# A change to a kernel

A Trainium2 kernel in raw Bass. Each change is traced through the code before it is run; then its result is given, and at the end why.

## The inputs

From the reference program:

~~~python
kernel_name = 'mk_sandwich_d2_jaxref_r8_8b0e7a'
~~~

The reference program's inputs, by name, type and shape:

~~~text
L0_attn_hidden_states: float32 [8, 256, 128]
L0_attn_Wq: float32 [128, 128]
L0_attn_bq: float32 [128]
L0_attn_Wqa: float32 [128, 16]
L0_attn_bqa: float32 [16]
L0_attn_Wk: float32 [128, 128]
L0_attn_bk: float32 [128]
L0_attn_Wka: float32 [128, 16]
L0_attn_bka: float32 [16]
L0_attn_Wt: float32 [128, 128]
L0_attn_bt: float32 [128]
L0_ffn_Wqkv: float32 [6, 128, 3072]
L0_ffn_q_scale: float32 [6, 64]
L0_ffn_k_scale: float32 [6, 64]
L0_ffn_Wo: float32 [6, 1024, 128]
L0_ffn_ln_g: float32 [6, 128]
L0_ffn_ln_b: float32 [6, 128]
L0_ffn_W1: float32 [6, 128, 682]
L0_ffn_b1: float32 [6, 682]
L0_ffn_W2: float32 [6, 341, 128]
L0_ffn_b2: float32 [6, 128]
L1_attn_W_left: float32 [256, 128]
L1_attn_conv_w: float32 [256, 1, 4]
L1_attn_conv_b: float32 [256]
L1_attn_W_delta: float32 [256, 256]
L1_attn_b_delta: float32 [256]
L1_attn_W_B: float32 [16, 256]
L1_attn_W_C: float32 [16, 256]
L1_attn_A_log: float32 [16]
L1_attn_W_right: float32 [256, 128]
L1_attn_ln_g: float32 [256]
L1_attn_ln_b: float32 [256]
L1_attn_W_out: float32 [128, 256]
L1_ffn_gate_w: float32 [128, 8]
L1_ffn_w1: float32 [8, 128, 512]
L1_ffn_w2: float32 [8, 512, 128]
~~~

## The kernel

This version passes the check below. Parts that the changes do not touch are left out, as marked.

~~~python
from contextlib import ExitStack
import numpy as np
import concourse.bass as bass
from concourse import mybir
F32 = mybir.dt.float32
ALU = mybir.AluOpType
ACT = mybir.ActivationFunctionType
AX = mybir.AxisListType
B, S, C = 8, 256, 128
T = B * S
CH = 512
NCH = T // CH
H0, DH0 = 16, 8
DEPTH, HEADS, DH, WIN = 6, 16, 64, 32
INNER = HEADS * DH
NP = HEADS // 2
UNIT = 512
NU = T // UNIT
# ... lines 19 to 21 left out
NEG = -3.0e37
# ... lines 23 to 26 left out
def view(buf, col, *pattern, p0=0, rows=128):
    a = buf[p0:p0 + rows, 0:1]
    return bass.AP(a.tensor, a.offset + col, [[a.ap[0][0], rows]] + [list(x) for x in pattern])
class Pool:
# ... lines 31 to 34 left out
    def __exit__(self, *e):
        self.mem.close()
        with self.nc.Block() as block:
            quarter = (len(self.used) + 3) // 4
            for k, engine in enumerate((block.sync, block.scalar, block.vector, block.gpsimd)):
# ... lines 40 to 44 left out
    def sb(self, name, cols, rows=128):
        return self.mem.enter_context(self.nc.sbuf_tensor(name, [rows, cols], F32))
    def banks(self, name):
        return [self.mem.enter_context(self.nc.psum_tensor(f"{name}{i}", [128, CH], F32)) for i in range(8)]
# ... lines 49 to 51 left out
class Norm:
# ... lines 53 to 70 left out
    def root(self, act, bank, eps, c):
# ... lines 72 to 74 left out
        act.activation(self.q[:, self.cols(c)], self.q[:, self.cols(c)], ACT.Exp, scale=-0.5).then_inc(self.rs, 1)
    def scale(self, dve, dst, c):
# ... lines 77 to 95 left out
    def vector_scale(self, dve, dst, add_to=None, added=None):
        for c in range(NCH):
            if add_to is not None and c:
                self.add(dve, dst, add_to, added, c - 1)
            self.scale(dve, dst, c)
# ... lines 101 to 103 left out
    for to, of in pairs:
        eng.dma_start(to, of).then_inc(sem, 16)
    return 16 * len(pairs)
def additive_attention(nc, io, x, con):
    scale = 1.0 / float(np.sqrt(DH0))
    with Pool(nc) as m:
# ... lines 110 to 112 left out
        sbias = m.sb("a_sbias", 2, rows=H0)
        h, q, k = m.sb("a_h", T), m.sb("a_q", T), m.sb("a_k", T)
        w = m.sb("a_w", T, rows=H0)
        mx, low, sm = (m.sb(f"a_{n}", B, rows=H0) for n in ("max", "low", "sum"))
        sb = m.sb("a_sb", 2, rows=H0)
# ... lines 118 to 120 left out
        bank = m.banks("a_bank")
# ... lines 122 to 124 left out
        s_score, s_max, s_low, s_exp, s_wide = (m.sem(f"a_{n}") for n in ("score", "max", "low", "exp", "wide"))
        s_mqk, s_wv, s_tmm, s_y, s_x = (m.sem(f"a_{n}") for n in ("mqk", "wv", "tmm", "y", "x"))
# ... lines 127 to 131 left out
        block = m.mem.enter_context(nc.Block())
        @block.sync
        def _(sp):
            load(sp, s_load, pairs)
        @block.tensor
# ... lines 137 to 160 left out
        @block.scalar
        def _(act):
# ... lines 163 to 171 left out
            for turn in range(2):
                for b in range(B):
                    if b % 2 == 0:
                        act.wait_ge(s_low, turn * NCH + b // 2 + 2)
                    act.activation(w[:, b * S:b * S + S], bank[b // 2][0:H0, (b % 2) * S:(b % 2) * S + S], ACT.Exp,
                                   scale=scale, bias=low[:, b:b + 1], accum_out=sm[:, b:b + 1]).then_inc(s_exp, 1)
            for b in range(B):
                if b % 2 == 0:
                    act.wait_ge(s_pooled, NCH + b // 2 + 1)
                act.activation(h[:, b * S:(b + 1) * S], q[:, b * S:(b + 1) * S], ACT.Copy,
                               scale=pool_k[:, b:b + 1]).then_inc(s_wv, 1)
            n2.scalar(act, bank, con.eps)
        @block.vector
        def _(dve):
# ... lines 186 to 188 left out
            dve.tensor_scalar(sb[:, :], sbias[:, :], scale, None, ALU.mult).then_inc(s_low, 1)
            dve.wait_ge(s_low, 1)
            for turn, (src, pooled) in enumerate(((q, pool_q), (k, pool_k))):
                for c in range(NCH):
                    two, n = slice(2 * c, 2 * c + 2), turn * NCH + c
                    dve.wait_ge(s_score, n + 1)
                    dve.tensor_reduce(mx[:, two], view(bank[c], 0, [S, 2], [1, S], rows=H0), AX.X, ALU.max).then_inc(s_max, 1)
                    dve.wait_ge(s_max, 2 * n + 1)
                    dve.tensor_scalar(mx[:, two], mx[:, two], sbias[:, turn:turn + 1], -scale, ALU.add,
# ... lines 198 to 200 left out
                for c in range(NCH):
# ... lines 202 to 208 left out
                    dve.tensor_reduce(raw[:, two], view(prod, c * CH, [S, 2], [1, S]), AX.X, ALU.add).then_inc(s_prod, 1)
# ... lines 210 to 212 left out
                    if turn == 0:
                        dve.wait_ge(s_k, c + 1)
                        for b in (2 * c, 2 * c + 1):
                            dve.tensor_scalar(k[:, b * S:(b + 1) * S], k[:, b * S:(b + 1) * S], pool_q[:, b:b + 1],
# ... lines 217 to 225 left out
def need(eng, sem, value):
    if not isinstance(value, int) or value > 0:
        eng.wait_ge(sem, value)
def local_attention(nc, io, x, con):
    NI = DEPTH * NU
    LAST = NI - 1
    with Pool(nc) as m:
        y = m.sb("y_t", T)
        ps = m.mem.enter_context(nc.psum_tensor("f_ps", [128, 8 * CH], F32))
        wq, wk, wv, wo = (m.sb(f"f_{n}", INNER) for n in ("wq", "wk", "wv", "wo"))
# ... lines 236 to 238 left out
        base_c, base_s = m.sb("f_basec", 2 * S), m.sb("f_bases", 2 * S)
        tab_c, tab_s = m.sb("f_tabc", 2 * S), m.sb("f_tabs", 2 * S)
# ... lines 241 to 244 left out
        xs = m.sb("f_xs", UNIT)
        v = m.sb("f_v", 8 * CH)
        raw, sq, shuf, rot, rn = (m.sb(f"f_{n}", 2 * UNIT) for n in ("raw", "sq", "shuf", "rot", "rn"))
        KOFF = UNIT + WIN
        qk = [m.sb(f"f_qk{b}", KOFF + UNIT) for b in range(2)]
        s = [m.sb(f"f_s{b}", UNIT) for b in range(2)]
        mx, sm, rc = m.sb("f_max", 8), m.sb("f_sum", 8), m.sb("f_rcp", 8)
        ptz = m.sb("f_ptz", 8 * 96)
        o = m.sb("f_o", NP * UNIT)
        xs2, cen, sq2, xn = (m.sb(f"f_{n}", UNIT) for n in ("xs2", "cen", "sq2", "xn"))
        gate, hid = m.sb("f_gate", 3 * UNIT), m.sb("f_hid", 3 * UNIT)
        sem = {n: m.sem("f_" + n) for n in (
            "const wv0 wv1 wqk0 wqk1 wo w1 w2 zero xs v_mm v a_mm raw sq n_mm ln rn shuf turned straight rot qk s_mm max "
            "shift exp sum rcp p t_mm ptz pv_mm o wo_mm y1 xs2 mean cen sq2 var ln2 rs2 scaled xn g_mm gelu h_mm hid "
            "w2_mm y2 fcol tab seen ahead").split()}
        bank = lambda k, n=1: view(ps, k * CH, *([[CH, n]] if n > 1 else []), [1, CH])
# ... lines 261 to 280 left out
        consts = [(cols[:, :], io["f_cols"]), (base_c[:, :], io["k_cos"]), (base_s[:, :], io["k_sin"]),
                  (same_head[:, :], io["k_same"]), (ident[:, :], io["k_ident"]), (mask[:, :], io["k_mask"]),
                  (halves[:, :], io["k_halves"])]
        n_const = 16 * len(consts)
        def weights(sp, r, t):
            for k, half in enumerate((slice(0, CH), slice(CH, INNER))):
                need(sp, sem["a_mm"], t * 8 - (4 if k == 0 else 0))
                sp.dma_start(wq[:, half], io["f_wq"][r][:, half]).then_inc(sem[f"wqk{k}"], 16)
                sp.dma_start(wk[:, half], io["f_wk"][r][:, half]).then_inc(sem[f"wqk{k}"], 16)
                need(sp, sem["v_mm"], t * 8 - (4 if k == 0 else 0))
                sp.dma_start(wv[:, half], io["f_wv"][r][:, half]).then_inc(sem[f"wv{k}"], 16)
# ... lines 292 to 297 left out
        n1 = Norm(m, con, "f_ln1", (o, o[:, T:2 * T]))
        n1_banks = [bank(k) for k in range(8)]
        n2 = Norm(m, con, "f_ln2", (v, v[:, T:2 * T]))
        body = ExitStack()
        block = body.enter_context(nc.Block())
        @block.sync
        def _(sp):
            load(sp, sem["const"], consts)
            weights(sp, 0, 0)
            with sp.Fori(1, DEPTH) as r:
                weights(sp, r, r * NU)
        @block.tensor
        def _(pe):
            def gather(sm_, value):
                if not isinstance(value, int) or value > 0:
                    pe.wait_ge(sm_, value)
                    pe.sem_inc(sem["seen"], 1)
            def values(i, q):
                need(pe, sem["xs"], i + 1)
                need(pe, sem[f"wv{q // 4}"], (i // NU) * 16 + 16)
                need(pe, sem["v"], i * 8 + q)
                if q == 7:
                    need(pe, sem["ln2"], i)
                if q == 0:
                    need(pe, sem["gelu"], i * 3 - 6 + 1 + G0)
# ... lines 323 to 330 stand in the diff
                need(pe, sem["xs"], i + 1)
                need(pe, sem[f"wqk{j // 4}"], (i // NU) * 32 + 32)
                if j == 0:
                    need(pe, sem["gelu"], i * 3 - 6 + 3 + G0)
                need(pe, sem["ln"], i * 8 + j)
                pe.matmul(bank(0), wq[:, 128 * j:128 * j + 128], xs[:, :], start=True, stop=True)
                pe.matmul(bank(1), wk[:, 128 * j:128 * j + 128], xs[:, :], start=True, stop=True).then_inc(sem["a_mm"], 1)
            def norms(i, j):
                need(pe, sem["sq"], i * 8 + j + 1)
                pe.matmul(bank(0), same_head[:, :], sq[:, 0:UNIT], start=True, stop=True)
                pe.matmul(bank(1), same_head[:, :], sq[:, UNIT:], start=True, stop=True).then_inc(sem["n_mm"], 1)
            def scores(i, j):
                gather(sem["qk"], i * 8 + j + 1)
                gather(sem["p"], i * 8 + j)
                if isinstance(i, int) and i + j == 0:
                    pe.wait_ge(n1.out, n1.n + NCH)
                    pe.sem_inc(sem["seen"], 1)
                    pe.wait_ge(sem["zero"], 2)
                    pe.sem_inc(sem["seen"], 1)
                t = qk[j % 2]
# ... lines 351 to 367 stand in the diff
            def mix(i, j):
                gather(sem["ptz"], i * 8 + j + 1)
# ... lines 370 to 382 stand in the diff
                if lo == 0:
                    need(pe, sem["wo"], (i // NU) * 16 + 16)
                    need(pe, sem["y2"], i + Y0)
                for j in range(lo, hi):
                    mm = pe.matmul(bank(3), wo[:, 128 * j:128 * j + 128], o[:, UNIT * j:UNIT * j + UNIT],
                                   start=(j == 0), stop=(j == NP - 1))
                if hi == NP:
                    mm.then_inc(sem["wo_mm"], 1)
            def mean(i):
                need(pe, sem["xs2"], i + 1)
                pe.matmul(bank(3), con.ones[:, :], xs2[:, :], start=True, stop=True).then_inc(sem["mean"], 1)
            def variance(i, run):
                need(pe, sem["sq2"], i + 1)
                if run:
                    need(pe, sem["v"], i * 8 + 8 + 7)
                pe.matmul(bank(2), con.ones[:, :], sq2[:, :], start=True, stop=True).then_inc(sem["var"], 1)
            def gate_mm(i, f):
                if f == 0:
                    need(pe, sem["xn"], i + 1)
                    need(pe, sem["w1"], (i // NU) * 16 + 16)
                f0, n = FB[f]
                pe.matmul(view(ps, GBANK[f] * CH, [1, CH], rows=n), w1[:, DI + f0:DI + f0 + n], xn[:, :],
                          start=True, stop=True).then_inc(sem["g_mm"], 1)
            def hid_mm(i, f):
                if f:
                    need(pe, sem["hid"], i * 3 + f + H0_)
                f0, n = FB[f]
                pe.matmul(view(ps, 3 * CH, [1, CH], rows=n), w1[:, f0:f0 + n], xn[:, :],
                          start=True, stop=True).then_inc(sem["h_mm"], 1)
            def w2_mm(i):
                need(pe, sem["w2"], (i // NU) * 16 + 16)
                need(pe, sem["hid"], i * 3 + 3 + H0_)
                for f, (f0, n) in enumerate(FB):
                    mm = pe.matmul(bank(3), w2[0:n, f * C:f * C + C], hid[0:n, f * UNIT:f * UNIT + UNIT],
                                   start=(f == 0), stop=(f == 2))
                mm.then_inc(sem["w2_mm"], 1)
            def slot(i, j, run, more, before):
                k = i - 1
                has, u, a = (run, i, j + 2) if j < 6 else (more, i + 1, j - 6)
                had1, u1, b1 = (run, i, j - 1) if j >= 1 else (before, k, 7)
# ... lines 423 to 444 stand in the diff
                    mean(k)
                if before and j == 6:
                    hid_mm(k, 1)
                if before and j == 7:
                    hid_mm(k, 2)
                if had1:
                    turn(u1, b1)
                if has:
                    norms(u, a)
                if before and j == 4:
                    variance(k, run)
                if before and j == 5:
                    if run:
                        need(pe, sem["v"], i * 8 + 8)
                    gate_mm(k, 0)
                    hid_mm(k, 0)
                if before and j == 7:
                    w2_mm(k)
            n1.tensor(pe, con.ones, n1_banks, x)
            pe.wait_ge(sem["const"], n_const)
            pe.wait_ge(sem["zero"], 1)
            def behind(j):
                if j == 6:
                    n2.var_mm(pe, con.ones, n2_bank[0], 0)
                if j == 7:
                    n2.var_mm(pe, con.ones, n2_bank[1], 1)
                for c in {2: range(3), 7: range(3, 4)}.get(j, ()):
                    pe.wait_ge(sem["y2"], ended(c))
                    n2.mean_mm(pe, con.ones, n2_bank[c], y, c)
                if j == 7:
                    n2.var_mm(pe, con.ones, n2_bank[2], 2)
                    n2.var_mm(pe, con.ones, n2_bank[3], 3)
            iterations(pe, slot, behind)
        @block.scalar
        def _(act):
            def value_copy(i, q):
                need(act, sem["v_mm"], i * 8 + q + 1)
                if q % 4 == 0:
                    need(act, sem["pv_mm"], i * 8 - 4 + q)
                act.activation(view(v, 2 * (q % 4) * CH + 256 * (q // 4), [CH, 2], [1, 256]),
                               view(ps, 2 * CH, [256, 2], [1, 256]), ACT.Copy).then_inc(sem["v"], 1)
            def raw_copy(i, j):
                need(act, sem["a_mm"], i * 8 + j + 1)
                need(act, sem["shuf"], i * 8 + j)
                need(act, sem["straight"], i * 8 + j)
                act.activation(view(raw, 0, [UNIT, 2], [1, UNIT]), bank(0, 2), ACT.Copy).then_inc(sem["raw"], 1)
                need(act, sem["raw"], i * 8 + j + 1)
                need(act, sem["n_mm"], i * 8 + j)
                act.activation(sq[:, :], raw[:, :], ACT.Square).then_inc(sem["sq"], 1)
            def inverse_norm(i, j):
                need(act, sem["n_mm"], i * 8 + j + 1)
                need(act, sem["qk"], i * 8 + j)
                act.activation(view(rn, 0, [UNIT, 2], [1, UNIT]), bank(0, 2), ACT.Ln, scale=float(2.0 ** 20)).then_inc(sem["ln"], 1)
                need(act, sem["ln"], i * 8 + j + 1)
                act.activation(rn[:, :], rn[:, :], ACT.Exp, scale=-0.5, bias=con.lift).then_inc(sem["rn"], 1)
            def spread(i, j):
                need(act, sem["t_mm"], i * 8 + j + 1)
                need(act, sem["pv_mm"], i * 8 + j)
                act.activation(view(ptz, 32, [96, 8], [1, 32]), view(ps, 6 * CH + 32, [64, 8], [1, 32]), ACT.Copy)
                act.activation(view(ptz, 0, [96, 8], [1, 32]), view(ps, 6 * CH, [64, 8], [1, 32]), ACT.Copy,
                               scale=halves[:, 0:1])
                act.activation(view(ptz, 64, [96, 7], [1, 32]), view(ps, 6 * CH + 64, [64, 7], [1, 32]), ACT.Copy,
                               scale=halves[:, 1:2]).then_inc(sem["ptz"], 1)
            def out_copy(i, j):
# ... lines 509 to 515 stand in the diff
                act.activation(gate[0:n, f * UNIT:f * UNIT + UNIT], view(ps, GBANK[f] * CH, [1, CH], rows=n),
                               ACT.Gelu, bias=fcol[0:n, 5 + f:6 + f]).then_inc(sem["gelu"], 1)
            def slot(i, j, run, more, before):
                k = i - 1
                has, u, a = (run, i, j + 2) if j < 6 else (more, i + 1, j - 6)
                had1, u1, b1 = (run, i, j - 1) if j >= 1 else (before, k, 7)
                had2, u2, b2 = (run, i, j - 2) if j >= 2 else (before, k, j + 6)
                if j == 0:
                    nc.scalar.preload_act_table_set(ACT_SET)
                if before and j == 6:
# ... lines 526 to 549 stand in the diff
                    inverse_norm(u, a)
                if before and j == 4:
                    need(act, sem["var"], k + 1)
                    act.activation(sq2[:, :], bank(2), ACT.Ln, bias=con.eps).then_inc(sem["ln2"], 1)
                    need(act, sem["ln2"], k + 1)
                    act.activation(sq2[:, :], sq2[:, :], ACT.Exp, scale=-0.5).then_inc(sem["rs2"], 1)
                if before and j == 5:
                    gelu(k, 0)
            nc.scalar.preload_act_table_set(ACT_SET)
            n1.scalar(act, n1_banks, con.eps)
            act.wait_ge(sem["const"], n_const)
            def behind(j):
                if j == 5:
                    for c in range(3):
                        n2.square(act, c)
                if j == 6:
                    n2.root(act, n2_bank[0], con.eps, 0)
                if j == 7:
                    n2.root(act, n2_bank[1], con.eps, 1)
                    n2.square(act, 3)
                    n2.root(act, n2_bank[2], con.eps, 2)
                    n2.root(act, n2_bank[3], con.eps, 3)
            iterations(act, slot, behind)
        @block.gpsimd
        def _(pool):
            def straight(i, j):
# ... lines 576 to 578 left out
                pool.tensor_tensor(view(rot, 0, [S, 4], [1, S]), view(raw, 0, [S, 4], [1, S]),
                                   view(tab_c, 0, [S, 2], [0, 2], [1, S]), ALU.mult).then_inc(sem["straight"], 1)
# ... lines 581 to 583 left out
            def slot(i, j, run, more, before):
                has, u, a = (run, i, j + 2) if j < 6 else (more, i + 1, j - 6)
                if has:
                    straight(u, a)
            iterations(pool, slot, lambda j: None)
        @block.vector
        def _(dve):
            def shift_in(to, unit, done):
                dve.tensor_scalar(to[0:64, :], y[0:64, bass.ds(unit * UNIT, UNIT)], 1.0, None, ALU.mult)
                for b in range(2):
                    mm = dve.tensor_scalar(to[64:128, b * S + 1:b * S + S], y[64:128, bass.ds(unit * UNIT + b * S, S - 1)],
                                           1.0, None, ALU.mult)
                mm.then_inc(done, 1)
            def tables(i):
                need(dve, sem["straight"], i * 8)
                need(dve, sem["turned"], i * 8)
                for k in range(2):
                    for tab, base, n in ((tab_c, base_c, 0), (tab_s, base_s, 1)):
                        ins = dve.tensor_scalar(tab[:, k * S:k * S + S], base[:, k * S:k * S + S],
                                                cols[:, bass.ds((i // NU) * 13 + (2 * k + n), 1)], None, ALU.mult)
                ins.then_inc(sem["tab"], 1)
            def rotate(i, j):
                need(dve, sem["raw"], i * 8 + j + 1)
                need(dve, sem["rot"], i * 8 + j)
                dve.sem_inc(sem["ahead"], 1)
                dve.stream_shuffle(shuf[:, :], raw[:, :], [(p + 16) % 32 for p in range(32)]).then_inc(sem["shuf"], 1)
                need(dve, sem["shuf"], i * 8 + j + 1)
                need(dve, sem["tab"], i + 1)
                dve.tensor_tensor(view(shuf, 0, [S, 4], [1, S]), view(shuf, 0, [S, 4], [1, S]),
                                  view(tab_s, 0, [S, 2], [0, 2], [1, S]), ALU.mult).then_inc(sem["turned"], 1)
            def normalise(i, j):
                need(dve, sem["rot"], i * 8 + j + 1)
                need(dve, sem["rn"], i * 8 + j + 1)
                dve.scalar_tensor_tensor(out=view(qk[j % 2], 0, [KOFF, 2], [1, UNIT]), in0=view(rn, 0, [UNIT, 2], [1, UNIT]),
                                         scalar=1e12, in1=view(rot, 0, [UNIT, 2], [1, UNIT]),
                                         op0=ALU.min, op1=ALU.mult).then_inc(sem["qk"], 1)
            def soft_a(i, j):
                t = s[j % 2]
                need(dve, sem["s_mm"], i * 8 + j + 1)
                dve.tensor_reduce(view(mx, 0, [4, 2], [1, 4]), view(ps, 4 * CH, [CH, 2], [64, 4], [1, 64]), AX.X,
                                  ALU.max).then_inc(sem["max"], 1)
                need(dve, sem["max"], i * 8 + j + 1)
                need(dve, sem["t_mm"], i * 8 + j - 1)
                dve.tensor_tensor(view(t, 0, [64, 2], [128, 4], [1, 64]), view(ps, 4 * CH, [CH, 2], [64, 4], [1, 64]),
                                  view(mx, 0, [4, 2], [1, 4], [0, 64]), ALU.subtract).then_inc(sem["shift"], 1)
            def soft_b(i, j):
                t = s[j % 2]
                need(dve, sem["exp"], i * 8 + j + 1)
                dve.tensor_reduce(view(sm, 0, [4, 2], [1, 4]), view(ps, 4 * CH, [CH, 2], [64, 4], [1, 64]), AX.X,
                                  ALU.add).then_inc(sem["sum"], 1)
                need(dve, sem["sum"], i * 8 + j + 1)
                dve.reciprocal(rc[:, :], sm[:, :]).then_inc(sem["rcp"], 1)
                need(dve, sem["rcp"], i * 8 + j + 1)
                dve.tensor_tensor(view(t, 0, [64, 2], [128, 4], [1, 64]), view(ps, 4 * CH, [CH, 2], [64, 4], [1, 64]),
                                  view(rc, 0, [4, 2], [1, 4], [0, 64]), ALU.mult).then_inc(sem["p"], 1)
            def hidden(i, f):
                n = FB[f][1]
                need(dve, sem["h_mm"], i * 3 + f + 1)
                need(dve, sem["gelu"], i * 3 + f + 1 + G0)
                dve.scalar_tensor_tensor(out=hid[0:n, f * UNIT:f * UNIT + UNIT], in0=view(ps, 3 * CH, [1, CH], rows=n),
                                         scalar=fcol[0:n, 2 + f:3 + f], in1=gate[0:n, f * UNIT:f * UNIT + UNIT],
                                         op0=ALU.add, op1=ALU.mult).then_inc(sem["hid"], 1)
            def slot(i, j, run, more, before):
                k = i - 1
                has, u, a = (run, i, j + 2) if j < 6 else (more, i + 1, j - 6)
                next1, u1, a1 = (run, i, j + 1) if j < 7 else (more, i + 1, 0)
                ycol = y[:, bass.ds((k % NU) * UNIT, UNIT)] if before else None
                if run:
                    soft_a(i, j)
                if before and j == 6:
                    hidden(k, 0)
                if before and j == 7:
                    hidden(k, 2)
                if next1:
                    normalise(u1, a1)
                if j == 6 and more:
                    tables(i + 1)
                if before and j == 6:
                    hidden(k, 1)
                if run:
                    soft_b(i, j)
                if has:
# ... lines 666 to 685 left out
                if j == 5 and more:
# ... lines 687 to 689 left out
                    shift_in(xs, (i + 1) % NU, sem["xs"])
# ... lines 691 to 693 left out
            for t in (xs, xs2):
                dve.memset(view(t, 0, [S, 2], [1, 1], p0=64, rows=64), 0.0)
            for t in qk:
                mm = dve.memset(t[:, UNIT:KOFF], 0.0)
# ... lines 698 to 705 left out
            def behind(j):
                for c in {3: range(3), 7: range(3, 4)}.get(j, ()):
                    n2.centre(dve, n2_bank[c], y, c)
                for c in range(NCH if j == 7 else 0):
                    n2.scale(dve, n2_out, c)
# ... lines 711 to 713 left out
def state_space(nc, io, x, con):
    BF16 = mybir.dt.bfloat16
    K = DN // 128
    with Pool(nc) as m:
        ps = m.mem.enter_context(nc.psum_tensor("s_ps", [128, 8 * CH], F32))
# ... lines 719 to 725 left out
        bc, res = m.sb("s_bc", T, rows=32), m.sb("s_res", T, rows=32)
# ... lines 727 to 732 left out
        bank = lambda k, n=1, rows=128: view(ps, k * CH, [1, n * CH], rows=rows)
        sem = {n: m.sem("s_" + n) for n in (
            "load pick left_mm left conv xl right_mm gate dpre_mm dpre dabs dexp dlog bc_mm bc split "
            "a_in a0 a1 a2 zero dx fin b_mm c_mm c_in decay drive scan prod acc gated mean cen sq var lv rstd nrm aff o_mm o").split()}
# ... lines 737 to 747 left out
        block = body.enter_context(nc.Block())
        part = lambda k, c: slice(k * T + c * CH, k * T + c * CH + CH)
        H = T // 2
        @block.sync
        def _(sp):
            load(sp, sem["load"], loads)
        @block.tensor
        def _(pe):
# ... lines 756 to 769 left out
            for c in range(NCH):
# ... lines 771 to 782 left out
                for r in range(K):
                    mm = pe.matmul(bank(6 + c % 2, rows=32), wbc[:, 32 * r:32 * r + 32], xl[:, part(r, c)],
# ... lines 785 to 801 left out
            def add(i, par, first=False):
                pe.wait_ge(sem["prod"], i + 1)
                for c in range(2):
                    mm = pe.matmul(bank(YB + c), ident[:, :], prod[par][:, c * CH:c * CH + CH],
                                   start=first, stop=True, skip_group_check=True)
# ... lines 807 to 813 left out
            for b, (h, k) in enumerate(BLOCKS):
# ... lines 815 to 820 left out
                add(base, 0, first=True)
# ... lines 822 to 856 left out
        @block.scalar
        def _(act):
# ... lines 859 to 862 left out
            def delta_in(c):
# ... lines 864 to 868 left out
                act.activation(bc[:, c * CH:c * CH + CH], bank(6 + c % 2, rows=32), ACT.Copy).then_inc(sem["bc"], 1)
# ... lines 870 to 875 left out
            for c in range(NCH):
                for k in range(K):
                    act.wait_ge(sem["left_mm"], 2 * c + k + 1)
                    act.activation(left[:, part(k, c)], bank(2 * (c % 2) + k), ACT.Copy).then_inc(sem["left"], 1)
# ... lines 880 to 889 left out
            act.activation(ae[:, :], ae[:, :], ACT.Exp, scale=-1.0).then_inc(sem["a1"], 1)
            act.wait_ge(sem["a1"], 1)
            act.activation(al[:, :], ae[:, :], ACT.Ln, bias=1.0).then_inc(sem["a2"], 1)
            def soft(h):
                for k in range(K):
                    a = slice(k * T + h * H, k * T + h * H + H)
                    act.wait_ge(sem["dabs"], 2 * K * (h + 1))
                    act.activation(left[:, a], left[:, a], ACT.Exp, scale=-1.0).then_inc(sem["dexp"], 1)
# ... lines 898 to 905 left out
            def step(h, k, i, n, par):
                need(act, sem["scan"], i)
                act.activation(view(ps, DB * CH + 1, [S, B // 2], [1, S - 1]),
                               view(delta, k * T + h * H + 1, [S, B // 2], [1, S - 1]),
                               ACT.Exp, scale=aneg[:, bass.ds(n, 1)]).then_inc(sem["decay"], 1)
                act.wait_ge(sem["c_mm"], i + 1)
                need(act, sem["prod"], i - 1)
                act.activation(view(cs[par], 0, [1, H]), view(ps, CB * CH, [1, H]), ACT.Copy).then_inc(sem["c_in"], 1)
# ... lines 914 to 927 left out
            def affine(c):
                for k in range(K):
                    act.wait_ge(sem["nrm"], K * c + k + 1)
                    act.activation(ysum[:, part(k, c)], ysum[:, part(k, c)], ACT.Identity, scale=cols[:, 8 * k + 6:8 * k + 7],
                                   bias=cols[:, 8 * k + 7:8 * k + 8]).then_inc(sem["aff"], 1)
            for c in range(NCH):
# ... lines 934 to 937 left out
                act.activation(z[:, a], z[:, a], ACT.Exp, scale=-0.5).then_inc(sem["rstd"], 1)
# ... lines 939 to 941 left out
            for c in range(NCH):
                act.wait_ge(sem["o_mm"], c + 1)
                act.activation(z[:, c * CH:c * CH + CH], bank(4 + c), ACT.Copy).then_inc(sem["o"], 1)
            last.scalar(act, n1_banks, con.eps)
        @block.gpsimd
# ... lines 947 to 959 left out
        @block.vector
        def _(dve):
# ... lines 962 to 964 left out
            for c in range(NCH):
                for k in range(K):
                    tap = lambda t: cols[:, 8 * k + t:8 * k + t + 1]
                    at, n = k * T + c * CH, 8 * c + 4 * k
# ... lines 969 to 971 left out
                    for s in range(1, 4):
                        dve.wait_ge(sem["conv"], n + s)
                        dve.scalar_tensor_tensor(out=view(delta, at + s, [S, 2], [1, S - s]),
                                                 in0=view(left, at, [S, 2], [1, S - s]), scalar=tap(3 - s),
                                                 in1=view(delta, at + s, [S, 2], [1, S - s]),
# ... lines 977 to 1014 left out
            dve.memset(view(ps, DB * CH, [S, B // 2], [1, 1]), 0.0).then_inc(sem["zero"], 1)
            dve.wait_ge(sem["zero"], 1)
            def drive(h, k, i, par):
                dve.wait_ge(sem["b_mm"], i + 1)
                need(dve, sem["prod"], i - 1)
                dve.tensor_tensor(st[par][:, :], dx[:, k * T + h * H:k * T + h * H + H], view(ps, BB * CH, [1, H]),
                                  ALU.mult).then_inc(sem["drive"], 1)
            def scan(i, par):
                dve.wait_ge(sem["drive"], i + 1)
                dve.wait_ge(sem["decay"], i + 1)
                dve.tensor_tensor_scan(st[par][:, :], view(ps, DB * CH, [1, H]), st[par][:, :], 0.0, ALU.mult,
                                       ALU.add).then_inc(sem["scan"], 1)
            def gated(b):
# ... lines 1028 to 1030 left out
                dve.tensor_tensor(ysum[:, a], gate[:, a], view(ps, YB * CH, [1, H]), ALU.mult).then_inc(sem["gated"], 1)
# ... lines 1032 to 1064 left out
def experts(nc, io, x, con):
    BE, HB = B * E8, HID // 128
    with Pool(nc) as m:
        ps = m.mem.enter_context(nc.psum_tensor("e_ps", [128, 8 * CH], F32))
# ... lines 1069 to 1072 left out
        row, mark, slot = (m.sb(f"e_{n}", S, rows=BE) for n in ("row", "mark", "slot"))
        zero_row = m.sb("e_zero", S, rows=BE)
        top = m.sb("e_top", 8, rows=BE)
        hot, hotp = ([m.sb(f"e_{n}{b}", 2 * 1024) for b in range(2)] for n in ("hot", "hotp"))
        back = m.sb("e_back", 4 * B * S)
# ... lines 1078 to 1081 left out
        bank = lambda k, n=CH, col=0, rows=128: view(ps, k * CH + col, [1, n], rows=rows)
        load_s, w_s = m.sem("e_load"), [m.sem(f"e_weights{b}") for b in range(2)]
        names = ("score max sub exp sum rcp prob zn_mm zn row_mm row top strike mark count slot back_mm sn hot gather xin "
                 "weigh turn_mm back h_mm h y_mm y out_mm out").split()
        sem = {n: m.sem("e_" + n) for n in names}
# ... lines 1087 to 1095 left out
        block = body.enter_context(nc.Block())
        @block.sync
# ... lines 1098 to 1105 left out
        @block.tensor
        def _(pe):
# ... lines 1108 to 1110 left out
            for half in range(2):
                for b in range(B):
                    mm = pe.matmul(bank(0, E8, half * BE + b * E8), z[:, (2 * b + half) * 128:(2 * b + half) * 128 + 128],
# ... lines 1114 to 1120 left out
            for half in range(2):
                mm = pe.transpose(bank(5, 128, 128 * half, rows=BE), pn[:, BE * half:BE * half + BE], ident[:, :])
            mm.then_inc(sem["row_mm"], 1)
            pe.wait_ge(sem["slot"], 2)
            for half in range(2):
                mm = pe.transpose(bank(6, BE, BE * half), slot[:, 128 * half:128 * half + 128], ident[0:BE, 0:BE])
            mm.then_inc(sem["back_mm"], 1)
            def gather(g):
                pe.wait_ge(sem["hot"], 2 * g + 2)
                for b in (2 * g, 2 * g + 1):
# ... lines 1131 to 1134 left out
                    for half in range(2):
                        t = 2 * b + half
                        at = half * 1024 + (b % 2) * CH
                        mm = pe.matmul(bank(b % 2), zn[:, 128 * t:128 * t + 128], hot[g % 2][:, at:at + CH],
                                       start=(half == 0), stop=(half == 1))
                    mm.then_inc(sem["gather"], 1)
            def turn(g):
                pe.wait_ge(sem["weigh"], 2 * g + 2)
                for q in range(4):
                    if g:
                        pe.wait_ge(sem["back"], 4 * (g - 1) + q + 1)
                    for p in range(2):
                        for half in range(2):
                            at = half * 1024 + (2 * q + p) * 128
                            mm = pe.transpose(bank(2 + q, 128, p * S + half * 128), hotp[g % 2][:, at:at + 128], ident[:, :])
# ... lines 1150 to 1157 left out
            with pe.Fori(0, E8 // 2) as g:
                for b in range(2):
# ... lines 1160 to 1165 left out
                    for k in range(HB):
                        pe.wait_ge(sem["h"], (g * 2 + b + 1) * HB + k + 1)
                        for q in range(4):
                            mm = pe.matmul(bank(4 + b, 128, 128 * q), h[b][:, k * CH + 128 * q:k * CH + 128 * q + 128],
                                           w2[b][:, 128 * k:128 * k + 128], start=(k == 0 and q == 0), stop=(k == HB - 1),
                                           skip_group_check=True)
                    mm.then_inc(sem["y_mm"], 1)
            pe.wait_ge(sem["y"], E8 + 2)
            for b in range(B):
                for p in range(E8 // 2):
                    at = p * 1024 + (b % 2) * CH + (b // 2) * 128
                    mm = pe.matmul(bank(b // 2, S, (b % 2) * S), yout[:, at:at + 128],
                                   back[:, (b * 4 + p) * S:(b * 4 + p) * S + S], start=(p == 0), stop=(p == 3))
# ... lines 1179 to 1185 left out
        @block.scalar
        def _(act):
# ... lines 1188 to 1190 left out
            act.activation(pn[:, :], pn[:, :], ACT.Exp).then_inc(sem["exp"], 1)
            for n in range(4):
                act.wait_ge(sem["zn_mm"], n + 1)
                act.activation(zn[:, n * CH:n * CH + CH], bank(1 + n), ACT.Copy).then_inc(sem["zn"], 1)
            def back_copy(g):
                for q in range(4):
                    act.wait_ge(sem["turn_mm"], 4 * g + q + 1)
                    act.activation(back[:, (g * E8 + 2 * q) * S:(g * E8 + 2 * q + 2) * S], bank(2 + q),
                                   ACT.Copy).then_inc(sem["back"], 1)
            for g in range(4):
                for b in (2 * g, 2 * g + 1):
                    act.wait_ge(sem["gather"], b + 1)
                    act.activation(view(xin, b * CAP, [CH, E8], [1, CAP]), view(ps, (b % 2) * CH, [CAP, E8], [1, CAP]),
                                   ACT.Copy).then_inc(sem["xin"], 1)
# ... lines 1205 to 1213 left out
            for n in range(4):
                act.wait_ge(sem["out_mm"], n + 1)
                act.activation(z[:, n * CH:n * CH + CH], bank(n), ACT.Copy).then_inc(sem["out"], 1)
            nc.scalar.preload_act_table_set(ACT_SET)
            n2.scalar(act, n2_banks, con.eps)
        @block.gpsimd
        def _(pool):
            for g in range(4):
                for half in range(2):
                    pool.wait_ge(sem["hot"], 2 * g + half + 1)
                    if g >= 2:
                        pool.wait_ge(sem["turn_mm"], 4 * (g - 1))
                    pool.tensor_tensor(view(hotp[g % 2], half * 1024, [CAP, 16], [1, CAP]),
                                       view(hot[g % 2], half * 1024, [CAP, 16], [1, CAP]),
                                       view(pn, half * BE + 2 * g * E8, [1, 16], [0, CAP]), ALU.mult).then_inc(sem["weigh"], 1)
        @block.vector
        def _(dve):
# ... lines 1231 to 1237 left out
            dve.tensor_reduce(mx[:, :], view(ps, 0, [E8, 16], [1, E8]), AX.X, ALU.max).then_inc(sem["max"], 1)
            dve.wait_ge(sem["max"], 1)
            dve.tensor_tensor(p3, view(ps, 0, [E8, 16], [1, E8]), view(mx, 0, [1, 16], [0, E8]), ALU.subtract).then_inc(sem["sub"], 1)
            dve.wait_ge(sem["exp"], 1)
# ... lines 1242 to 1248 left out
            dve.tensor_copy(row[:, :], bank(5, S, rows=BE)).then_inc(sem["row"], 1)
            dve.wait_ge(sem["row"], 1)
# ... lines 1251 to 1266 left out
            for g in range(4):
                for half in range(2):
# ... lines 1269 to 1271 left out
                    dve.tensor_tensor(view(hot[g % 2], half * 1024, [CAP, 16], [1, CAP]),
                                      view(sn, half * BE + 2 * g * E8, [1, 16], [0, CAP]),
                                      view(iota, 0, [0, 16], [1, CAP]), ALU.is_equal).then_inc(sem["hot"], 1)
            with dve.Fori(0, E8 // 2) as g:
                for b in range(2):
                    dve.wait_ge(sem["y_mm"], g * 2 + b + 3)
                    for r in range(2):
                        ins = dve.tensor_scalar(yout[64 * b:64 * b + 64, bass.ds(g * 1024 + r * CH, CH)],
                                                view(ps, (4 + b) * CH, [1, CH], p0=64 * r, rows=64), 1.0, None, ALU.mult)
# ... lines 1281 to 1284 left out
class Constants:
    def __init__(self, nc, ctx, io):
# ... lines 1287 to 1289 left out
        def sb(name, cols, rows=128):
            return ctx.enter_context(nc.sbuf_tensor(name, [rows, cols], F32))
        self.ones = sb("k_ones", C)
        self.head8 = sb("k_head8", C, rows=H0)
# ... lines 1294 to 1298 left out
def sandwich(nc, io, out):
    with ExitStack() as sems, ExitStack() as ctx:
# ... lines 1301 to 1303 left out
        with nc.Block() as block:
            @block.sync
# ... lines 1306 to 1313 left out
        with nc.Block() as block:
            @block.sync
# ... lines 1316 to 1319 left out
def dim_order():
    q, r = np.divmod(np.arange(DH), 32)
    order = np.where(r < 16, 16 * q + r, 32 + 16 * q + r - 16)
    return order, (order + 32) % 64
def constants():
    f = np.float32
    k = {"k_ones": np.full((C, C), 1.0 / C, f)}
    k["k_head8"] = np.repeat(np.eye(H0, dtype=f), DH0, axis=1)
    k["k_lift"] = np.full((C, 1), 10 * np.log(2.0), f)
    k["k_ident"] = np.eye(C, dtype=f)
    k["k_same"] = np.kron(np.eye(2, dtype=f), np.ones((DH, DH), f))
    half = np.arange(0, DH, 2, dtype=f)
    freqs = np.arange(S, dtype=f)[:, None] * (f(1.0) / f(10000.0) ** (half / f(DH)))[None, :]
    freqs = np.concatenate([freqs, freqs], -1)
    base = (half + f(0.4 * DH)) / f(1.4 * DH)
    power = (np.arange(S, dtype=f) - f(S // 2)) / f(WIN // 2)
    xscale = base[None, :] ** power[:, None]
    xscale = np.concatenate([xscale, xscale], -1).astype(f)
    order, _ = dim_order()
    sign = np.where(np.arange(DH) < DH // 2, f(-1), f(1))
    for name, t in (("k_cos", np.cos(freqs)), ("k_sin", np.sin(freqs) * sign)):
        qk = np.concatenate([(t * xscale).T[order], (t * (f(1.0) / xscale)).T[order]], 1)
        k[name] = np.ascontiguousarray(np.tile(qk, (2, 1)).astype(f))
    i, c = np.arange(128)[:, None] % WIN, np.arange(2 * WIN)[None, :]
    even = (np.arange(128)[:, None] // WIN) % 2 == 0
    own = (c < WIN) == even
    seen = np.where(own, c % WIN <= i, c % WIN >= i)
    first = seen & (own | (np.arange(128)[:, None] >= WIN))
    k["k_mask"] = np.concatenate([np.where(z, f(0), f(NEG)) for z in (first, seen, first, seen)], 1)
    k["k_ones2"] = np.full((C, C), 1.0 / DN, f)
    pick = np.tile(np.eye(2 * DS, dtype=f)[:, :, None], (3, 1, C)).reshape(6 * DS, 2 * DS * C)
    k["k_pick"] = pick
    k["k_iota"] = np.tile(np.arange(CAP, dtype=f), (C, 1))
    lower = (np.arange(128) % 64 < WIN).astype(f)
    k["k_halves"] = np.stack([lower, 1 - lower], 1)
    k["k_eps"] = np.full((C, 1), LN_EPS, f)
    return k
def arrange(i):
    def col(a):
        return np.ascontiguousarray(np.asarray(a).reshape(-1, 1))
    a = {"x": np.ascontiguousarray(np.asarray(i["L0_attn_hidden_states"]).reshape(T, C).T)}
    for n in ("Wq", "Wk", "Wt", "Wqa", "Wka"):
        a["a_" + n.lower()] = np.ascontiguousarray(i["L0_attn_" + n])
    for n in ("bq", "bk", "bt", "bqa", "bka"):
        a["a_" + n] = col(i["L0_attn_" + n])
    order, partner = dim_order()
    wqkv = np.asarray(i["L0_ffn_Wqkv"]).reshape(DEPTH, C, 3, HEADS, DH)
    a["f_wq"], a["f_wk"] = (np.ascontiguousarray(wqkv[:, :, n][..., order].reshape(DEPTH, C, INNER)) for n in range(2))
    a["f_wv"] = np.ascontiguousarray(wqkv[:, :, 2].reshape(DEPTH, C, INNER))
    a["f_wo"] = np.ascontiguousarray(np.asarray(i["L0_ffn_Wo"]).reshape(DEPTH, NP, 128, C).transpose(0, 2, 1, 3).reshape(DEPTH, 128, INNER))
    a["f_w1"] = np.ascontiguousarray(i["L0_ffn_W1"])
    w2 = np.zeros((DEPTH, 3, 128, C), np.float32)
    b1 = np.zeros((DEPTH, 2, 3, 128), np.float32)
# ... lines 1373 to 1378 left out
    for n, name in enumerate(("q_scale", "k_scale")):
        g = np.asarray(i["L0_ffn_" + name]).T
        for t, o in enumerate((order, partner)):
            cols[:, :, 2 * n + t] = np.concatenate([g[o], g[o]], 0)
    cols[:, :, 4], cols[:, :, 5], cols[:, :, 12] = (np.asarray(i["L0_ffn_" + n]).T for n in ("ln_g", "ln_b", "b2"))
    cols[:, :, 6:12] = b1.transpose(3, 0, 1, 2).reshape(128, DEPTH, 6)
    a["f_cols"] = cols.reshape(128, DEPTH * 13)
    def rows(w):
# ... lines 1387 to 1390 left out
    a["s_wd"], a["s_wo"] = rows(L3["W_delta"].T), rows(L3["W_out"].T)
    a["s_wbc"] = rows(np.concatenate([L3["W_B"], L3["W_C"]], 0).T)
# ... lines 1393 to 1395 left out
    a["s_cols"] = rows(np.concatenate([L3["conv_w"].reshape(DN, 4)] + [L3[n].reshape(DN, 1) for n in
                                      ("conv_b", "b_delta", "ln_g", "ln_b")], 1))
    return a
def kernel(**inputs):
# ... lines 1400 to 1407 left out
    return np.ascontiguousarray(r.results[0]["out_x"].T).reshape(B, S, C)
~~~

## The check

Each version is built for the chip and then run in the instruction-level simulator with its race detector on. The run must end, and the outputs must be finite and agree with the reference within bounds. A version can fail by a data race, a semaphore race, a deadlock, NaN or inf, wrong values, a read of memory that it has not written, or a refusal by the build. The simulator fills memory that was never written with NaN and refuses most reads of bytes that still belong to an earlier tile. The race detector takes semaphore waits and drains, with what follows from them, as order. Queue order serves between TensorE's matmuls and transposes, except in the row-tile case below; on another engine it does not order a compute instruction's write after an earlier compute instruction's read, whatever the distance. It also counts as data races, when nothing orders them, two engines on one PSUM bank and 32-partition quadrant, reads included; two matmuls from different row tiles of one tiling mode into one bank and quadrant; and two Pool instructions in which different Q7 cores both read or both write the same 16 partitions, the cores being counted from each operand's start partition. A wait on an engine's compute instruction covers its earlier compute instructions. Most reads of SBUF or PSUM bytes last written under another tensor's name are refused, padding included.

## Change 1, to the kernel above

~~~diff
--- before.py
+++ after.py
@@ -323,8 +323,9 @@
                 for r in range(2):
                     for h in range(2):
                         at = 128 * (q % 4) + 64 * r
+                        head = h if q % 4 < 2 else 1 - h
                         mm = pe.matmul(view(ps, 2 * CH + 256 * r, [1, 256], p0=64 * h, rows=64), xs[:, at:at + 64],
-                                       view(wv, CH * (q // 4) + 64 * h, [128, 4], [1, 64]),
+                                       view(wv, CH * (q // 4) + 64 * head, [128, 4], [1, 64]),
                                        start=(r == 0), stop=True, skip_group_check=True)
                 mm.then_inc(sem["v_mm"], 1)
             def project(i, j):
@@ -351,17 +352,19 @@
                 for h in range(2):
                     pe.matmul(view(ps, (4 + h) * CH, [1, 256]), identb[:, :], maskb[:, :], start=True, stop=False,
                               skip_group_check=True)
-                for h in range(2):
-                    for w in range(UNIT // WIN):
+                for h, half in ((0, 0), (1, 0), (1, 1), (0, 1)):
+                    out = 4 + (h ^ half)
+                    for w in range(8 * half, 8 * half + 8):
                         keys = (view(t, KOFF + WIN * w, [-WIN, 2], [1, WIN], p0=64 * h, rows=64) if w % 2 == 0
                                 else view(t, KOFF + WIN * (w - 1), [1, 2 * WIN], p0=64 * h, rows=64))
-                        mm = pe.matmul(view(ps, (4 + h) * CH + (w // 4) * 64, [1, 64], p0=WIN * (w % 4), rows=WIN),
+                        mm = pe.matmul(view(ps, out * CH + (w // 4) * 64, [1, 64], p0=WIN * (w % 4), rows=WIN),
                                        t[64 * h:64 * h + 64, WIN * w:WIN * w + WIN], keys, start=False, stop=True,
                                        skip_group_check=True)
                 mm.then_inc(sem["s_mm"], 1)
             def turn(i, j):
                 need(pe, sem["p"], i * 8 + j + 1)
                 need(pe, sem["ptz"], i * 8 + j)
+                need(pe, sem["o"], i * 8 + j)
                 for t in range(4):
                     mm = pe.transpose(view(ps, 6 * CH + 128 * t, [1, 128]), s[j % 2][:, 128 * t:128 * t + 128], ident[:, :])
                 mm.then_inc(sem["t_mm"], 1)
@@ -370,13 +373,16 @@
                 gather(sem["o"], i * 8 + j)
                 if j % 4 == 0:
                     gather(sem["v"], i * 8 + j + 4)
-                for p in range(8):
-                    n = 96 if p < 7 else 64
-                    for h in range(2):
-                        mm = pe.matmul(view(ps, 7 * CH + 64 * p, [1, n], p0=64 * h, rows=64),
-                                       v[64 * h:64 * h + 64, p * CH + 64 * j:p * CH + 64 * j + 64],
-                                       ptz[64 * h:64 * h + 64, 96 * p:96 * p + n],
-                                       start=(p == 0), stop=(p == 7), skip_group_check=True)
+                for block in range(4):
+                    n = 96 if block < 3 else 64
+                    for half in range(2):
+                        p = 4 * half + block
+                        for r in range(2):
+                            head = r ^ half
+                            mm = pe.matmul(view(ps, (6 + half) * CH + 64 * p, [1, n], p0=64 * head, rows=64),
+                                           v[64 * r:64 * r + 64, p * CH + 64 * j:p * CH + 64 * j + 64],
+                                           ptz[64 * r:64 * r + 64, 96 * p:96 * p + n],
+                                           start=(block == 0), stop=(block == 3), skip_group_check=True)
                 mm.then_inc(sem["pv_mm"], 1)
             def wo_part(i, lo, hi):
                 need(pe, sem["o"], i * 8 + hi)
@@ -423,22 +429,20 @@
                 had2, u2, b2 = (run, i, j - 2) if j >= 2 else (before, k, j + 6)
                 if run:
                     scores(i, j)
+                if had2:
+                    mix(u2, b2)
                 if before and j == 2:
                     wo_part(k, 6, 8)
                 if before and j == 6:
                     need(pe, sem["ln"], i * 8 + 8 if run else 0)
                     gate_mm(k, 1)
                     gate_mm(k, 2)
-                if j == 6 and had2:
-                    mix(u2, b2)
                 if has:
                     if j == 7:
                         values(u, a)
                     project(u, a)
                     if j != 7:
                         values(u, a)
-                if j != 6 and had2:
-                    mix(u2, b2)
                 if before and j < 2:
                     wo_part(k, 3 * j, 3 * j + 3)
                 if before and j == 3:
@@ -509,7 +513,8 @@
                 need(act, sem["pv_mm"], i * 8 + j + 1)
                 if j == 0:
                     need(act, sem["wo_mm"], i)
-                act.activation(o[:, UNIT * j:UNIT * j + UNIT], bank(7), ACT.Copy).then_inc(sem["o"], 1)
+                act.activation(view(o, UNIT * j, [S, 2], [1, S]), view(ps, 6 * CH, [CH + S, 2], [1, S]),
+                               ACT.Copy).then_inc(sem["o"], 1)
             def gelu(i, f):
                 n = FB[f][1]
                 need(act, sem["g_mm"], i * 3 + f + 1)
@@ -526,24 +531,22 @@
                     gelu(k, 1)
                     gelu(k, 2)
                     nc.scalar.preload_act_table_set(ACT_SET)
+                if had2:
+                    out_copy(u2, b2)
+                if run:
+                    need(act, sem["shift"], i * 8 + j + 1)
+                    act.activation(view(ps, 4 * CH, [CH, 2], [64, 4], [1, 64]), view(s[j % 2], 0, [64, 2], [128, 4], [1, 64]),
+                                   ACT.Exp, scale=8.0).then_inc(sem["exp"], 1)
                 if has:
                     raw_copy(u, a)
                 if before and j == 4:
                     need(act, sem["cen"], k + 1)
                     act.activation(sq2[:, :], cen[:, :], ACT.Square).then_inc(sem["sq2"], 1)
-                if has and j == 5:
-                    value_copy(u, a)
-                if run:
-                    need(act, sem["shift"], i * 8 + j + 1)
-                    act.activation(view(ps, 4 * CH, [CH, 2], [64, 4], [1, 64]), view(s[j % 2], 0, [64, 2], [128, 4], [1, 64]),
-                                   ACT.Exp, scale=8.0).then_inc(sem["exp"], 1)
-                if has and j != 5:
+                if has:
                     value_copy(u, a)
                 if before and j == 5:
                     need(act, sem["scaled"], k + 1)
                     act.activation(xn[:, :], xn[:, :], ACT.Identity, scale=fcol[:, 0:1], bias=fcol[:, 1:2]).then_inc(sem["xn"], 1)
-                if had2:
-                    out_copy(u2, b2)
                 if had1:
                     spread(u1, b1)
                 if has:
~~~

### Trace

1. The hunks, in order.
 - `values`: the new `head` swaps the two `wv` column halves when `q % 4 >= 2`. It touches bank 2 and, through `value_copy`, buffer `v`.
 - `scores`: the loop becomes `(h, half)` in the order (0,0), (1,0), (1,1), (0,1), with `out = 4 + (h ^ half)`. It touches banks 4 and 5.
 - `turn`: gains `need(pe, sem["o"], i * 8 + j)` before the transposes into bank 6.
 - `mix`: output moves from bank 7 alone to banks 6 and 7, with `head = r ^ half`.
 - PE `slot`: `mix` moves to directly after `scores`.
 - `out_copy`: reads bank 6 columns 0 to 255 and bank 7 columns 256 to 511.
 - ScalarE `slot`: `out_copy` goes first, then Exp, then `raw_copy`; `value_copy` is no longer split on j == 5.

2. `values`. For q = 0, r = 0 the stationary is `xs[:, 0:64]`, all 128 rows, and output goes to partitions 64h, bank 2, columns 0 to 255. For q = 2 partitions 0 to 63 receive odd heads and 64 to 127 even heads; for q = 3 likewise. `value_copy` puts (q % 4, r) at v block 2*(q % 4)+r, so blocks 0 to 3 are straight and blocks 4 to 7 swapped. K = 128 gives one row position. Does any consumer of `v` keep the old meaning? The printed reader is `mix`, which uses `head = r ^ half` with half = 1 for p = 4 to 7, so the two swaps match.

3. Softmax layout. Windows w = 0..7 fill groups w // 4 = 0, 1, and w = 8..15 fill groups 2, 3. Head 0 goes to bank 4 for groups 0, 1 and to bank 5 for groups 2, 3. `soft_a` writes `s` at 128*group + 64*(bank - 4). After the transposes partitions 0 to 63 hold head 0 in blocks 0 to 3 and head 1 in blocks 4 to 7. `ptz` keeps that, and `mix` with r = 0, half = 1 sends it to head 1 at partitions 64 to 127. The values agree. The mask is the same for both heads, so swapping banks leaves it right.

4. `mix` columns. half = 0 writes bank 6 at 0-95, 64-159, 128-223 and 192-255. half = 1 has p = 4..7 and writes bank 7 at 256-351 up to 448-511. The old p = 3 spill into 256-287 is dropped. Does that lose a term? Window 8 starts the second sequence, at column 256 = S, and `first` in `k_mask` excludes the previous window there, so the dropped contribution was zero. Every column `out_copy` reads is written: 6*CH + 0..255, and 6*CH + CH + S = bank 7 column 256 onward.

5. `mix` accumulation flags and row tiles. Per bank: bank 6 partitions 0-63 come from r = 0, and 64-127 from r = 1; bank 7 partitions 64-127 come from r = 0, and 0-63 from r = 1. Each bank and quadrant sees one row tile only. Each starts at block 0 with `start=True`; on first writing, later columns overwrite and overlaps add. This place is sound.

6. Bank 6 sharing. `turn(i, j)` writes all of bank 6, `spread` reads it, then `mix(i, j)` writes it, then `out_copy` reads it. `mix` gathers `ptz` >= i*8+j+1, which follows `spread`. The next `turn(i, j+1)` waits `o` >= i*8+j+1, which is exactly `out_copy(i, j)` done. So the PE overwrite of bank 6 follows the ScalarE read.

7. Does the new `o` wait make a cycle? Take slot j = 3: PE runs scores(3), mix(1), project(5), values(5), turn(2), norms(5). turn(2) needs o from out_copy(1). ScalarE slot 3 begins with out_copy(1), which needs pv_mm from mix(1), earlier in the PE slot. mix(1) needs `ptz` from spread(1), at ScalarE slot 2, which needs turn(1) in PE slot 2. Exp(3) needs `shift`, from VectorE after scores(3). No cycle. For j % 4 == 0, mix(i,0) at slot 2 needs v >= 8i+4, issued by values(3) in slot 1; mix(i,4) at slot 6 needs 8i+8, from values(7) in slot 5. `wo_part(k,6,8)` at slot 2 needs o from mix(k,7), run in slot 1. At j = 6 ScalarE does gelu(k,1), gelu(k,2) before out_copy; PE issues mix(4), then both gate matmuls, with no dependence on that out_copy. `GBANK` is left out, so its banks are not judged here.

8. `scores`, run by hand for one trip. The stationary is `t[64 * h:64 * h + 64, ...]`, K = 64, M = 32, so h selects row tile 0 (rows 0-63) or row tile 64 (rows 64-127), in one tiling mode.
 - (0,0): out = 4; w = 0 writes bank 4, partitions 0-31, columns 0-63; w = 4 writes the same quadrant, columns 64-127.
 - (1,0): out = 5, row tile 64.
 - (1,1): out = 4 + (1 ^ 1) = 4; w = 8 writes bank 4, partitions 0-31, columns 128-191, from row tile 64.
 - (0,1): out = 5; w = 15 writes bank 5, partitions 96-127, from row tile 0.
 Bank 4 is therefore written by both row tiles in every quadrant, as is bank 5. Before the change h alone chose the bank, so each bank had one row tile.

9. Is anything ordering w = 0 of (0,0) against w = 8 of (1,1)? All the `gather` calls and the `zero` wait stand before the mask matmuls. Between the two runs lie only the eight matmuls of (1,0), with no wait, no drain, and `s_mm` is raised only after the last matmul. The columns are disjoint, but the Trainium skill's PSUM page states that two TensorE writes from different row tiles of one tiling mode into one bank and quadrant raise a collision, and that software must synchronise them. Its TensorE page does say matmuls complete in program order, yet the check excepts row tiles from queue order. The eight intervening matmuls lend distance and no semaphore. The suspicion stands.

10. Could the mask matmuls help? They use all of `identb` as stationary, come before both runs, and separate neither from the other. The conflict recurs on every call of `scores`, from i = 0, j = 0.

11. Weighing. The remapped values, columns, bank 6 handoff and waits agree across the hunks. The row tile sharing in banks 4 and 5 is present on every schedule and is met at the first `scores`. It raises no NaN or build refusal by itself. The forecast is a PSUM conflict reported as a data race.

Verdict before the run: it fails with a data race (chance of passing: 7 in 100).

### Result

The version failed with a data race.

~~~text
PsumBankConflict: PSUM bank conflict (core 0): PE WRITE(f_ps) and the earlier PE WRITE(f_ps) both use PSUM bank 4, partitions 0-31, and nothing orders them: the earlier instruction is PE instruction #83 and engine PE is only synchronized with PE instructions through #74. PSUM collision: two Tensor Engine matmuls from different row tiles (stationary operands at SBUF partitions 0 and 64, tiling mode 64x32) write the same PSUM bank quadrant (partitions 0-31 and 0-31) without ordering. The PE array runs different row tiles of one tiling mode concurrently; on trn2 this is NRT error 1004 (PSUM_COLLISION) at 4 or more fp32 columns per matmul and silently wrong sums at 1-2 columns.
Prior Instruction I-652 :  PE Matmult out=[dt.float32@f_ps_set+2112:[[4096, 32], [1, 64]]] in=[dt.float32@f_qk0_set+672:[[1056, 64], [-32, 2], [1, 32]], dt.float32@f_qk0_set+128:[[1056, 64], [1, 32]]] start_tensor_calc=False stop_tensor_calc=True tile_size=(64, 32) tile_position=(0, 0) 
Current Instruction I-664 :  PE Matmult out=[dt.float32@f_ps_set+2176:[[4096, 32], [1, 64]]] in=[dt.float32@f_qk0_set+68384:[[1056, 64], [-32, 2], [1, 32]], dt.float32@f_qk0_set+67840:[[1056, 64], [1, 32]]] start_tensor_calc=False stop_tensor_calc=True tile_size=(64, 32) tile_position=(64, 0) 
~~~

## Trying a fix

Steps 8 and 9 found it: I-652 is window 4 of `(0,0)`, row tile 0, and I-664 is window 8 of `(1,1)`, row tile 64, both in bank 4, partitions 0-31. Bank 5 has the mirrored pair. One completion wait after `(1,0)` orders both.

~~~diff
--- before.py
+++ after.py
@@ -256,5 +256,5 @@
         sem = {n: m.sem("f_" + n) for n in (
             "const wv0 wv1 wqk0 wqk1 wo w1 w2 zero xs v_mm v a_mm raw sq n_mm ln rn shuf turned straight rot qk s_mm max "
-            "shift exp sum rcp p t_mm ptz pv_mm o wo_mm y1 xs2 mean cen sq2 var ln2 rs2 scaled xn g_mm gelu h_mm hid "
+            "shift exp sum rcp p t_mm ptz pv_mm o wo_mm y1 xs2 mean cen sq2 var ln2 rs2 scaled xn g_mm gelu h_mm hid s_half "
             "w2_mm y2 fcol tab seen ahead").split()}
         bank = lambda k, n=1: view(ps, k * CH, *([[CH, n]] if n > 1 else []), [1, CH])
@@ -361,4 +361,7 @@
                                        t[64 * h:64 * h + 64, WIN * w:WIN * w + WIN], keys, start=False, stop=True,
                                        skip_group_check=True)
+                    if h and not half:
+                        mm.then_inc(sem["s_half"], 1)
+                        need(pe, sem["s_half"], i * 8 + j + 1)
                 mm.then_inc(sem["s_mm"], 1)
             def turn(i, j):
~~~

The last matmul of `(1,0)` raises `s_half`, and its wait covers `(0,0)` too, so both banks change row tile in order. The next call is already ordered through `p`. One increment per call matches `i * 8 + j + 1`, and the wait depends only on issued matmuls, so it adds no cycle. One more semaphore is taken. The left-out bank choices and a fault hidden behind the first stop are the remaining risks; the printed handoffs and values agree. Chance of passing: 87 in 100.

The patched version passed the check.

The run confirms that one completion wait on `s_half` between the two pairs of runs cures the conflict in banks 4 and 5; the patched version was not run on a chip. The swapped layout of the change stays whole. The wait also holds `(1,1)` until `(1,0)` is complete and `(0,1)` until `(0,0)` is complete. Each of these pairs shares a row tile and needed no wait. The single wait covers both banks, and no printed line shows another place to mend.

## Why change 1 failed

The deciding rule, in the message and the Trainium skill's PSUM page, is that different row tiles of one tiling mode may not write one bank and quadrant unordered. Before the change, `(4 + h) * CH` gave each bank one row tile within a call, and the wait on `p` parted the calls.

A chip could be harmed too (not run): where two such writes overlap in time the skill measured error 1004 at 4 or more fp32 columns, and these matmuls write 64. Whether writes with eleven matmuls between them do overlap is not shown here.

The trace in hindsight. The forecast was right, for the real cause, and steps 8 and 9 decided it. Step 9 paired w = 0 with w = 8, while the message names w = 4, which step 8 listed as the later write to the same quadrant from the same row tile; both pairs conflict.

Step 10 spoke of `identb`, whose definition is left out, but only its place before both runs mattered. Step 7 left `GBANK` open. The first run stopped at `scores` and could not settle that doubt or the bank 6 handoff of step 6. The patched version keeps those lines and passed, so the check found no fault in either. No second fault showed.

To carry over. When matmuls with K below 128 are redirected to other PSUM banks, list for each bank and quadrant the start partition of every stationary operand; two row tiles of one tiling mode there need a completion wait, a drain or an order that follows from one between them, even at disjoint columns.
